# A change to a kernel

A Trainium2 kernel in raw Bass. Each change is traced through the code before it is run; then its result is given, and at the end why.

## The inputs

From the reference program:

~~~python
kernel_name = 'mk_conv_seq_d2_conv_nchw512_56f4fe'
~~~

The reference program's inputs, by name, type and shape:

~~~text
x: float32 [4, 512, 64, 64]
L0_conv_wq: float32 [512, 512]
L0_conv_wk: float32 [512, 512]
L0_conv_wv: float32 [512, 512]
L0_conv_dw_kernel: float32 [1536, 1, 5, 5]
L0_conv_pw_kernel: float32 [1536, 8, 1, 1]
L0_conv_proj_kernel: float32 [512, 1024, 1, 1]
L0_conv_bn_gamma: float32 [512]
L0_conv_bn_beta: float32 [512]
L0_conv_bn_mean: float32 [512]
L0_conv_bn_var: float32 [512]
L1_conv_w_branch: float32 [4, 128, 512]
L1_conv_b_branch: float32 [4, 128]
L1_conv_bn_gamma: float32 [4, 128]
L1_conv_bn_beta: float32 [4, 128]
L1_conv_w_att1: float32 [64, 512]
L1_conv_b_att1: float32 [64]
L1_conv_w_att2: float32 [512, 64]
L1_conv_b_att2: float32 [512]
L1_conv_w_fuse: float32 [512, 512]
L1_conv_b_fuse: float32 [512]
L1_conv_ln_gamma: float32 [512]
L1_conv_ln_beta: float32 [512]
~~~

## The kernel

This version passes the check below. Parts that the changes do not touch are left out, as marked.

~~~python
import itertools
from contextlib import ExitStack
import concourse.bass as bass
from concourse import mybir
F32 = mybir.dt.float32
F32R = mybir.dt.float32r
ALU = mybir.AluOpType
ACT = mybir.ActivationFunctionType
AX_X = mybir.AxisListType.X
P = 128
B, C, H, W = 4, 512, 64, 64
N = H * W
KT = C // P
HD = 8
HEADS = C // HD
HS = 4
SH = HEADS // HS
CH = 512
NCH = N // CH
CR = CH // W
KS = 5
HALO = KS // 2
TS = 4
PL = TS * TS
TG = (H + 2 * HALO) // TS
TN = TG * TG
TO = H // TS
TT = TO * TO
HV = TT // P
HT = P // TO
SHIFTS = [(a, b) for a in range(2) for b in range(2)]
M = HD * PL
NTAP = len(SHIFTS) * PL
# ... lines 34 to 43 left out
       "b_att2", "b_fuse", "ln_gamma", "ln_beta"]
def attention(nc, banks, io, dram):
    with ExitStack() as ctx:
        def sb(name, shape):
            return ctx.enter_context(nc.sbuf_tensor(name, shape, F32))
        def sem(name):
            return ctx.enter_context(nc.semaphore(name))
        XR, LR, TB = 2, 4, 4
        with nc.sbuf_tensor("x_sb", [P, XR, KT, CH], F32) as x_sb:
            pass
        x_lo = ctx.enter_context(nc.sbuf_tensor("x_lo", [P, XR, KT, CH], F32R))
        x_hi = ctx.enter_context(nc.sbuf_tensor("x_hi", [P, XR, KT, CH], F32R))
        with nc.sbuf_tensor("w_sb", [P, KT, 3, P], F32) as w_sb:
            pass
        w_lo = ctx.enter_context(nc.sbuf_tensor("w_lo", [P, KT, 3, P], F32R))
        w_hi = ctx.enter_context(nc.sbuf_tensor("w_hi", [P, KT, 3, P], F32R))
        taps = sb("taps", [P, 2, 3 * LR, GT])
        compact = sb("compact", [P, 2, CH])
        tiles = sb("tiles", [P, TB, 2, 3, TN])
        relu_q = sb("relu_q", [P, PL, TT])
        relu_c = sb("relu_c", [P, PL, TT])
        key_t = sb("key_t", [P, 2, 4, P])
        value_t = sb("value_t", [P, 2, 4, P + 1])
# ... lines 67 to 77 stand in the diff
        key_sum = sb("key_sum", [P, 1])
        den_sb = sb("den_sb", [P, CH])
        inverse = sb("inverse", [P, 2, CH])
        out_sb = sb("out_sb", [P, 2, CH])
        ident = sb("ident", [P, P])
        mask = sb("mask", [P, SH])
        const_loaded = sem("att_const_loaded")
        zeroed = sem("zeroed")
        zero_rows = sem("zero_rows_written")
        cleared = sem("att_cleared")
        x_loaded = [sem(f"x_loaded{i}") for i in range(XR)]
        x_rounded = sem("x_rounded")
        x_split = [sem("x_split_v"), sem("x_split_p")]
        w_loaded = sem("w_loaded")
        w_rounded = sem("w_rounded")
        w_split = sem("w_split")
        taps_loaded = [sem(f"taps_loaded{i}") for i in range(2)]
        compacted = sem("compacted")
        w_proj_loaded = sem("w_proj_loaded")
        qkv_ready = sem("qkv_ready")
        evac = [sem(f"{n}_evacuated") for n in "qkv"]
        tile_written = [sem(f"tile_written{i}") for i in range(TB)]
        turned = sem("turned")
        key_t_ready = sem("key_t_ready")
        value_t_ready = sem("value_t_ready")
        chunk_scored = sem("chunk_scored")
        scores_ready = sem("scores_ready")
        key_sum_ready = sem("key_sum_ready")
        scores_masked = sem("scores_masked")
        score_turned = sem("score_turned")
        score_t_ready = sem("score_t_ready")
        w_mixed = sem("w_mixed")
        bn_loaded = sem("bn_rows_loaded")
        bn_shifted = sem("bn_rows_shifted")
        bn_rooted = sem("bn_rows_rooted")
        bn_inverted = sem("bn_rows_inverted")
        w_out_ready = sem("w_out_ready")
        w_out_written = sem("w_out_written")
        sums_placed = sem("key_sums_placed")
        summed = sem("den_summed")
        den_written = sem("inverse_written")
        inverse_loaded = [sem(f"inverse_loaded{i}") for i in range(2)]
        den_evac = sem("den_evac")
        inverted = sem("inverted")
        divided = sem("divided")
        out_written = [sem(f"out_written{i}") for i in range(2)]
        tiles_loaded = [sem(f"tiles_loaded{i}") for i in range(LR)]
# ... lines 125 to 130 stand in the diff
        conv_q_loaded = sem("conv_q_loaded")
        T_Q, T_K, T_V = range(3)
        X_DVE, X_POOL = slice(0, KT - 1), slice(KT - 1, KT)
        KEY_BANK, VALUE_BANK, SCORE_BANK, DEN_BANK = banks[3], banks[4], banks[5], banks[6]
        CONV_BANKS = ((banks[0], banks[3]), (banks[1], banks[4]), (banks[2], banks[7]))
        W_BANKS = (banks[5], banks[7])
        def at(it, half, j):
            return 2 * NCH * it + NCH * half + j
        def pairs(eng, first, steady, final):
            first()
            with eng.Fori(0, IT - 1) as it:
                steady(it)
            final(IT - 1)
        def buffer(j):
            return j % 2 + 2 * (j // 4)
        def window(j, t):
            a, c = 1 - j // 4, 1 - j % 2
            return tiles[:, buffer(j), :, t, :].rearrange("p r (a c) -> p r a c", c=TG)[:, :, a:a + TO, c:c + TO]
        def chunk_of(bank):
            return bank[:, :].rearrange("p (r a c) -> p r a c", a=TO, c=TO)
        def plain_r(j):
            return TS * ((j // 2 + HALO) % TS) + HALO * (1 - j % 2)
        def rows(q, j):
            return q[:, :, 2 * TO * j:2 * TO * (j + 1)]
        with nc.Block() as block:
            @block.sync
            def _(sp):
# ... lines 158 to 163 left out
                def load_taps(it, n):
                    sp.dma_start(taps[:, n % 2, :, :].rearrange("p g t -> p (g t)"),
                                 io["taps"][it % HS][:, n * 3 * LR * GT:(n + 1) * 3 * LR * GT]).then_inc(taps_loaded[n % 2], 16)
# ... lines 167 to 176 left out
                def load_head(h):
                    sp.dma_start(loaded[:, h % LR, :, :].rearrange("p t s -> p (t s)"),
                                 dram["tiles"][h * HD:(h + 1) * HD].rearrange("i r n -> (i r) n")
                                 ).then_inc(tiles_loaded[h % LR], 16)
                def write_q(it, h):
                    sp.wait_ge(cevac[T_Q], SH * it + h + 1)
# ... lines 183 to 190 left out
                def load_inverse(it, half, j):
                    sp.wait_ge(divided, START + at(it, half, j) - 1)
                    sp.dma_start(inverse[:, j % 2, :],
                                 dram["inverse"][half][j * SH:(j + 1) * SH, None, :].to_broadcast([SH, HD, CH])
# ... lines 195 to 198 left out
                def plain(it, conv_of):
# ... lines 200 to 205 left out
                                for i in range(2):
                                    load_inverse(conv_of, 1, i)
                            if j >= 4:
                                for i in range(2 * j - 8, 2 * j - 6):
                                    spill(conv_of, 1, i)
                                    if i + 2 < NCH:
                                        load_inverse(conv_of, 1, i + 2)
                        if j + XR < NCH:
                            sp.wait_ge(qkv_ready, 3 * (NCH * it + j + 1))
                            load_x(it, j + XR)
                        write_tiles(it, j)
                        if conv_of is not None:
                            if j == 4:
                                write_w(conv_of, 1)
                            if j == 6:
                                load_w_proj(it, 0)
                    for n in range(TB):
                        sp.wait_ge(tile_written[n], 16 * START + 32 * (it + 1))
                    for h in range(LR):
                        load_head(h)
                def conv(it, last):
                    for h in range(SH):
                        write_q(it, h)
                        if h + LR < SH:
                            sp.wait_ge(columns_ready, SH * it + h + 1)
                            load_head(h + LR)
                        if h == 4 or h == 8 or (not last and h in (12, 15)):
                            n = {4: 2, 8: 3, 12: 4, 15: 5}[h]
                            sp.wait_ge(toeplitz_ready, SH * it + LR * (n - 1))
                            load_taps(it + n // 4, n % 4)
                        if not last and h == 1:
                            load_weights(it + 1)
                        if not last and h in (3, 5):
                            load_x(it + 1, h // 2 - 1)
                        if h == 6:
                            write_w(it, 0)
                        if h == 8:
                            load_w_proj(it, 1)
                        if h == 1:
                            write_inverse(it, 0)
                        if h == 2:
                            sp.wait_ge(den_written, 16 * START + 32 * it + 16)
                            for i in range(2):
                                load_inverse(it, 0, i)
                        if 5 <= h < NCH + 5:
                            spill(it, 0, h - 5)
                            if h - 3 < NCH:
                                load_inverse(it, 0, h - 3)
                    for i in range(2):
                        sp.wait_ge(q_written[i], 16 * START + 16 * (SH // 2) * (it + 1))
                    sp.wait_ge(divided, START + at(it, 0, 0))
                    sp.wait_ge(zero_rows, 32 * B)
                    sp.dma_start(relu_c[:, :, :],
                                 dram["conv_q"].rearrange("j (o r) s -> (j o) r s", o=HD)).then_inc(conv_q_loaded, 16)
                def first():
# ... lines 261 to 266 left out
                    sp.dma_start(mask[:, :], io["head_mask"]).then_inc(const_loaded, 16)
# ... lines 268 to 272 left out
                    for b in range(B):
                        for row in (0, H2 - 1):
                            sp.dma_start(dram["x2"][b].rearrange("m p n -> p m n")[:, :, row * W2:(row + 1) * W2],
                                         relu_c[:, 0:KT, 0:W2]).then_inc(zero_rows, 16)
# ... lines 277 to 296 left out
            def _(pe):
# ... lines 298 to 308 left out
                def turn(it, j):
# ... lines 310 to 312 left out
                    for t, bank in ((T_K, KEY_BANK), (T_V, VALUE_BANK)):
                        for n in range(4):
                            last = nc.tensor.matmul(bank[:, n * P:(n + 1) * P], compact[:, t - T_K, n * P:(n + 1) * P], ident[:, :],
                                                    start=True, stop=True, is_transpose=True)
                    last.then_inc(turned, 1)
                def score(it, j):
                    pe.wait_ge(key_t_ready, NCH * it + j + 1)
                    pe.wait_ge(value_t_ready, NCH * it + j + 1)
                    for n in range(4):
                        last = nc.tensor.matmul(SCORE_BANK[:, 0:P + 1], key_t[:, j % 2, n, :], value_t[:, j % 2, n, :],
                                                start=(j == 0 and n == 0), stop=(j == NCH - 1 and n == 3))
                    last.then_inc(chunk_scored, 1)
                def turn_scores(it, half):
                    pe.wait_ge(scores_masked, 2 * it + half + 1)
                    nc.tensor.matmul(W_BANKS[half][:, 0:P], score_n[:, :], ident[:, :],
                                     start=True, stop=True, is_transpose=True).then_inc(score_turned, 1)
                def mix_weights(it, half):
                    pe.wait_ge(score_t_ready, 2 * it + half + 1)
                    pe.wait_ge(w_proj_loaded, 32 * it + 16 * half + 16)
                    nc.tensor.matmul(W_BANKS[half][:, :], score_t[:, :], w_proj[:, :],
                                     start=True, stop=True).then_inc(w_mixed, 1)
                def denominate(it, half):
                    pe.wait_ge(sums_placed, 2 * it + half + 1)
                    if half == 0:
                        pe.wait_ge(evac[T_Q], NCH * (it + 1))
                    else:
# ... lines 339 to 345 stand in the diff
                    pe.wait_ge(w_split, it + 1)
                    for j in range(NCH):
                        qkv(it, j)
                        if conv_of is not None:
                            if j == 1:
                                turn_scores(conv_of, 1)
                            if j == 2:
                                mix_weights(conv_of, 1)
                            if j == 1:
                                denominate(conv_of, 1)
                        if j >= 2:
                            score(it, j - 2)
                        if j >= 1:
                            turn(it, j - 1)
                    score(it, NCH - 2)
                    turn(it, NCH - 1)
                    score(it, NCH - 1)
                    denominate(it, 0)
                def conv_head(it, h):
                    w = toeplitz[:, h % 2, :, :].rearrange("p t (d m) -> p t d m", m=M)
                    q_bank, k_bank, v_bank = (of[h % 2] for of in CONV_BANKS)
                    x_q = loaded[:, h % LR, T_Q, :].rearrange("p (a c) -> p a c", c=TG)
                    pe.wait_ge(tiles_loaded[h % LR], 16 * (SH // LR) * it + 16 * (h // LR) + 16)
                    pe.wait_ge(toeplitz_ready, SH * it + h + 1)
                    if h >= 2:
                        pe.wait_ge(cevac[T_Q], SH * it + h - 1)
                    for d, (a, b) in enumerate(SHIFTS):
# ... lines 373 to 388 stand in the diff
                    pe.wait_ge(key_t_ready, NCH * (it + 1))
                    pe.wait_ge(value_t_ready, NCH * (it + 1))
                    pe.wait_ge(w_out_ready, START + 2 * it)
                    for h in range(SH):
                        conv_head(it, h)
                        if h == 0:
                            turn_scores(it, 0)
                        if h == 1:
                            mix_weights(it, 0)
                    for t in range(3):
                        pe.wait_ge(cevac[t], SH * (it + 1))
                    pe.wait_ge(w_out_ready, START + 2 * it + 1)
                    for n in range(HV * PL):
                        last = nc.tensor.matmul(SCORE_BANK[:, 0:P + 1], ckey_t[:, n, :], cvalue_t[:, n, :],
                                                start=(n == 0), stop=(n == HV * PL - 1))
                    last.then_inc(scores_ready, 1)
                def first():
                    pe.wait_ge(const_loaded, 32)
                    plain(0, None)
                def steady(it):
                    conv(it)
                    plain(it + 1, it)
# ... lines 411 to 417 left out
            def _(act):
                def copy(to, source):
                    return nc.scalar.activation(to, source, ACT.Copy)
                def round_x(it, j):
                    act.wait_ge(x_loaded[j % XR], 16 * (NCH // XR) * it + 16 * (j // XR + 1))
                    for tiles_of in (X_POOL, X_DVE):
                        copy(x_hi[:, j % XR, tiles_of, :], x_sb[:, j % XR, tiles_of, :]).then_inc(x_rounded, 1)
                def query(it, j):
                    act.wait_ge(qkv_ready, 3 * NCH * it + 3 * j + T_Q + 1)
                    r = plain_r(j)
                    nc.scalar.activation(relu_q[:, r:r + 2, :].rearrange("p r s -> p (r s)"), banks[T_Q][:, :], ACT.Relu)
                    act.wait_ge(tile_written[buffer(j)], 16 * START + 32 * it + 16 * (j // 2 % 2))
                    copy(window(j, T_Q), chunk_of(banks[T_Q])).then_inc(evac[T_Q], 1)
                def key(it, j):
                    act.wait_ge(qkv_ready, 3 * NCH * it + 3 * j + T_K + 1)
                    copy(window(j, T_K), chunk_of(banks[T_K])).then_inc(evac[T_K], 1)
                def value_by_position(it, j):
                    act.wait_ge(turned, NCH * it + j + 1)
                    act.wait_ge(chunk_scored, NCH * it + max(j - 1, 0))
                    copy(value_t[:, j % 2, :, 0:P], VALUE_BANK[:, :].rearrange("p (n m) -> p n m", m=P)).then_inc(value_t_ready, 1)
                def scores_to_mix(it, half):
                    act.wait_ge(score_turned, 2 * it + half + 1)
                    copy(score_t[:, :], W_BANKS[half][:, 0:P]).then_inc(score_t_ready, 1)
                def plain(it, conv_of):
                    if conv_of is not None:
                        act.wait_ge(divided, START + at(conv_of, 1, 0))
                    for j in range(NCH):
                        if j >= 2:
                            value_by_position(it, j - 2)
                        if conv_of is not None:
                            if j == 2:
                                scores_to_mix(conv_of, 1)
# ... lines 450 to 455 stand in the diff
                def gather(it, h):
                    act.wait_ge(tiles_loaded[h % LR], 16 * (SH // LR) * it + 16 * (h // LR) + 16)
# ... lines 458 to 467 stand in the diff
                            gather(it, h + 1)
# ... lines 469 to 474 stand in the diff
                            round_x(it + 1, 0)
                        act.wait_ge(head_done, SH * it + h + 1)
                        to = cvalue_t[:, :, h * HD:(h + 1) * HD].rearrange("p (s r) o -> p s r o", s=HV)
                        copy(to, CONV_BANKS[T_V][h % 2][:, 0:HV * M].rearrange("p (s o r) -> p s r o", o=HD, r=PL)).then_inc(cevac[T_V], 1)
                def first():
                    round_x(0, 0)
                    act.wait_ge(bn_shifted, 1)
                    nc.scalar.activation(out_sb[:, 1, :], out_sb[:, 1, :], ACT.Sqrt).then_inc(bn_rooted, 1)
                    act.wait_ge(cleared, 3)
                    plain(0, None)
                def steady(it):
                    conv(it, False)
                    plain(it + 1, it)
                def final(it):
                    conv(it, True)
                    scores_to_mix(it, 1)
                pairs(act, first, steady, final)
            @block.vector
            def _(dve):
                def keys_by_position(it, j):
                    dve.wait_ge(turned, NCH * it + j + 1)
                    dve.wait_ge(chunk_scored, NCH * it + max(j - 1, 0))
                    nc.vector.tensor_scalar(key_t[:, j % 2, :, :].rearrange("p n m -> p (n m)"), KEY_BANK[:, :],
                                            0.0, None, ALU.max).then_inc(key_t_ready, 1)
                def mask_scores(it, half):
                    if half:
                        dve.wait_ge(scores_ready, it + 1)
                    else:
                        dve.wait_ge(chunk_scored, NCH * (it + 1))
# ... lines 504 to 513 stand in the diff
                                            SCORE_BANK[:, 0:P].rearrange("p (h d) -> p h d", d=HD),
                                            mask[:, :, None].to_broadcast([P, SH, HD]), ALU.mult).then_inc(scores_masked, 1)
                def split_x(it, j):
                    dve.wait_ge(x_rounded, 2 * NCH * it + 2 * j + 2)
                    nc.vector.tensor_tensor(x_lo[:, j % XR, X_DVE, :], x_sb[:, j % XR, X_DVE, :],
                                            x_hi[:, j % XR, X_DVE, :].bitcast(F32), ALU.subtract).then_inc(x_split[0], 1)
                def split_weights(it):
                    dve.wait_ge(w_loaded, 16 * (it + 1))
                    nc.vector.tensor_copy(w_hi[:, :, :, :], w_sb[:, :, :, :]).then_inc(w_rounded, 1)
                    dve.wait_ge(w_rounded, it + 1)
                    nc.vector.tensor_tensor(w_lo[:, :, :, :], w_sb[:, :, :, :], w_hi[:, :, :, :].bitcast(F32),
                                            ALU.subtract).then_inc(w_split, 1)
                def value(it, j):
                    dve.wait_ge(qkv_ready, 3 * NCH * it + 3 * j + T_V + 1)
                    dve.wait_ge(tile_written[buffer(j)], 16 * START + 32 * it + 16 * (j // 2 % 2))
                    nc.vector.tensor_copy(window(j, T_V), chunk_of(banks[T_V])).then_inc(evac[T_V], 1)
                def compress(it, j):
                    dve.wait_ge(turned, NCH * it + j)
                    for t in (T_K, T_V):
                        dve.wait_ge(evac[t], NCH * it + j + 1)
                        last = nc.vector.tensor_copy(
                            compact[:, t - T_K, :].rearrange("p (r a c) -> p r a c", a=TO, c=TO), window(j, t))
                    last.then_inc(compacted, 1)
                def invert(it, half):
                    dve.wait_ge(summed, 2 * it + half + 1)
                    dve.wait_ge(den_written, 16 * START + 16 * (2 * it + half))
                    nc.vector.tensor_scalar(den_sb[:, :], DEN_BANK[:, :], EPS_ATT, None, ALU.add).then_inc(den_evac, 1)
                    dve.wait_ge(den_evac, START + 2 * it + half + 1)
                    nc.vector.reciprocal(den_sb[:, :], den_sb[:, :]).then_inc(inverted, 1)
                def divide(it, half, j):
                    dve.wait_ge(inverse_loaded[j % 2], 16 * (NCH * it + NCH // 2 * half + j // 2) + 16)
                    dve.wait_ge(out_written[j % 2], 16 * START + 16 * (NCH * it + NCH // 2 * half + j // 2))
                    factor = inverse[:, j % 2, :].rearrange("p (y x s) -> p y x s", y=TS, x=TS)
                    q = rows((relu_q, relu_c)[half], j).rearrange("p (y x) s -> p y x s", x=TS)
                    image = out_sb[:, j % 2, :].rearrange("p (a y c x) -> p a y x c", y=TS, x=TS, c=TO)
                    for n in range(2):
                        last = nc.vector.tensor_tensor(image[:, n], q[:, :, :, n * TO:(n + 1) * TO],
                                                       factor[:, :, :, n * TO:(n + 1) * TO], ALU.mult)
                    last.then_inc(divided, 1)
                def mixed_weights(it, half):
# ... lines 554 to 559 stand in the diff
                            mixed_weights(conv_of, 1)
                        if j >= 2:
                            keys_by_position(it, j - 2)
                        if conv_of is not None:
                            if j == 2:
                                invert(conv_of, 1)
                            if j >= 4:
                                for i in range(2 * j - 8, 2 * j - 6):
                                    divide(conv_of, 1, i)
                        if j + 1 < NCH:
# ... lines 570 to 578 stand in the diff
                        dve.wait_ge(cready[T_K], SH * it + h + 1)
                        to = ckey_t[:, :, h * HD:(h + 1) * HD].rearrange("p (s r) o -> p s r o", s=HV)
# ... lines 581 to 586 stand in the diff
                            mixed_weights(it, 0)
                        if more and h == 7:
                            split_weights(it + 1)
                    if more:
                        split_x(it + 1, 0)
                    mask_scores(it, 1)
                def first():
                    for s in (divided, w_out_ready, den_evac):
                        dve.sem_inc(s, START)
                    nc.vector.memset(score_d[:, :], 0.0)
                    nc.vector.memset(relu_c[:, 0:KT, 0:W2], 0.0).then_inc(zeroed, 1)
                    split_weights(0)
                    split_x(0, 0)
                    dve.wait_ge(bn_loaded, 16)
                    nc.vector.tensor_scalar(out_sb[:, 1, :], out_sb[:, 1, :], EPS_BN, None, ALU.add).then_inc(bn_shifted, 1)
                    dve.wait_ge(bn_rooted, 1)
                    nc.vector.reciprocal(scale_row[:, :], out_sb[:, 1, :]).then_inc(bn_inverted, 1)
                    dve.wait_ge(bn_inverted, 1)
                    nc.vector.tensor_tensor(scale_row[:, :], scale_row[:, :], out_sb[:, 0, :], ALU.mult).then_inc(bn_inverted, 1)
                    nc.vector.memset(value_t[:, :, :, P:P + 1], 1.0)
                    nc.vector.memset(cvalue_t[:, :, P:P + 1], 1.0).then_inc(cleared, 1)
                    dve.wait_ge(cleared, 3)
# ... lines 609 to 612 left out
                    plain(it + 1, it)
                def final(it):
                    conv(it, False)
                    invert(it, 1)
                    mixed_weights(it, 1)
                    for j in range(NCH):
                        divide(it, 1, j)
                pairs(dve, first, steady, final)
            @block.gpsimd
            def _(pool):
                def split_x(it, j):
                    pool.wait_ge(x_rounded, 2 * NCH * it + 2 * j + 1)
                    nc.gpsimd.tensor_tensor(x_lo[:, j % XR, X_POOL, :], x_sb[:, j % XR, X_POOL, :],
                                            x_hi[:, j % XR, X_POOL, :].bitcast(F32), ALU.subtract).then_inc(x_split[1], 1)
                def build(it, h):
                    if h % LR == 0:
                        pool.wait_ge(taps_loaded[h // LR % 2], 32 * it + 16 * (h // LR // 2) + 16)
                    if h >= 2:
                        pool.wait_ge(head_done, SH * it + h - 1)
                    for t in range(3):
                        g = taps[:, h // LR % 2, 3 * (h % LR) + t, :]
                        tap = g[:, 0:NTAP].rearrange("p (d r) -> p d r", r=PL)[:, :, None, :].to_broadcast(
                            [P, len(SHIFTS), HD, PL])
# ... lines 636 to 641 stand in the diff
                    for j in range(NCH):
                        if j + 1 < NCH:
                            split_x(it, j + 1)
                        if j in (3, 5):
                            build(it, j // 2 - 1)
                def conv(it, last):
                    for h in range(2, SH):
                        build(it, h)
                    if not last:
                        split_x(it + 1, 0)
                def first():
                    split_x(0, 0)
                    for n in range(2):
                        nc.gpsimd.memset(tiles[:, 2 * n:2 * n + 2, :, :, :].rearrange("p b r t s -> p (b r t s)"), 0.0).then_inc(cleared, 1)
                    plain(0)
                def steady(it):
                    conv(it, False)
                    plain(it + 1)
                def final(it):
                    conv(it, True)
                pairs(pool, first, steady, final)
def edges(nc, banks, io, dram, out):
    with ExitStack() as ctx:
        def sb(name, shape):
            return ctx.enter_context(nc.sbuf_tensor(name, shape, F32))
        def sem(name):
            return ctx.enter_context(nc.semaphore(name))
        XR = CR + 2
        LAG = 3
        HALF = TILES // 2
        PIX = CR * W2
# ... lines 673 to 721 left out
        names = ["side", "smooth", "dx", "diag", "rows", "sobel_v", "sobel_h", "vert", "cross",
# ... lines 723 to 775 left out
        with nc.Block() as block:
            @block.sync
            def _(sp):
# ... lines 779 to 798 left out
                def load_rows(b, j, k, written=None):
                    used = START + chunk(b, j)
                    rows = dram["x2"][b][k][:, bass.ds(j * PIX, XR * W2)]
# ... lines 802 to 807 left out
                    sp.dma_start(xb[:, k, :], rows).then_inc(xb_loaded[k], 16)
# ... lines 809 to 816 left out
                def step(pj, mj, slot, prev_p, prev_m, fresh):
                    rows = mj is not None and not fresh
                    if rows:
# ... lines 820 to 830 left out
                    if rows:
# ... lines 832 to 873 left out
            def _(pe):
# ... lines 875 to 918 left out
                def drain(p, b):
                    pass
# ... lines 921 to 1044 left out
            def _(dve):
                def start():
# ... lines 1047 to 1059 left out
                    nc.vector.tensor_tensor(scale[:, :], scale[:, :], v("bn0_gamma"), ALU.mult).then_inc(scaled, 1)
                    dve.wait_ge(scaled, 2)
                    nc.vector.tensor_tensor(root[:, :], scale[:, :], shift[:, :], ALU.mult).then_inc(rooted, 1)
                    dve.wait_ge(rooted, 2)
                    nc.vector.tensor_tensor(shift[:, :], v("bn0_beta"), root[:, :], ALU.subtract).then_inc(scaled, 1)
                    nc.vector.tensor_scalar(bn_scale[:, :], v("bn1_gamma"), float((1.0 + EPS_BN) ** -0.5), None,
                                            ALU.mult).then_inc(ready, 1)
                    dve.wait_ge(ready, 2)
                    nc.vector.tensor_tensor(bn_shift[:, :], bn_scale[:, :], v("b_branch"), ALU.mult).then_inc(ready, 1)
# ... lines 1069 to 1071 left out
                    nc.vector.tensor_scalar(z_shift[:, :], v("b_fuse"), banks[4][:, 0:1], None, ALU.subtract).then_inc(ready, 1)
                    nc.vector.tensor_reduce(row_sum[:, :], w_fuse[:, :, :], AX_X, ALU.add).then_inc(ready, 1)
                    dve.wait_ge(ready, 6)
                    nc.vector.tensor_scalar(row_sum[:, :], row_sum[:, :], 1.0 / C, None, ALU.mult).then_inc(ready, 1)
                    dve.wait_ge(ready, 7)
                    for k in range(KT):
                        nc.vector.tensor_scalar(w_fuse[:, k, :], w_fuse[:, k, :], row_sum[:, k:k + 1], None,
                                                ALU.subtract).then_inc(ready, 1)
# ... lines 1080 to 1088 left out
                def stencils(b, j, k):
# ... lines 1090 to 1096 left out
                    nc.vector.tensor_tensor(dx, x[:, :, 2:W2], x[:, :, 0:W], ALU.subtract).then_inc(done["dx"], 1)
                    dve.wait_ge(done["side"], n)
                    nc.vector.scalar_tensor_tensor(out=smooth, in0=x[:, :, 1:W + 1], scalar=2.0, in1=side,
                                                   op0=ALU.mult, op1=ALU.add).then_inc(done["smooth"], 1)
                    dve.wait_ge(done["dx"], n)
                    dve.wait_ge(branched, START + n - 2)
                    nc.vector.tensor_tensor(maps_of[:, 2, :, :], dx[:, 2:XR, :], dx[:, 0:CR, :], ALU.subtract).then_inc(done["diag"], 1)
                    nc.vector.tensor_tensor(sobel_h[:, s, :, :], dx[:, 2:XR, :], dx[:, 0:CR, :], ALU.add).then_inc(done["rows"], 1)
# ... lines 1105 to 1108 left out
                    nc.vector.tensor_tensor(sobel_v[:, s, :, :], smooth[:, 2:XR, :], smooth[:, 0:CR, :],
                                            ALU.subtract).then_inc(done["sobel_v"], 1)
                    if k >= 1:
                        sums(n - 1, 1 - s, 1)
                    dve.wait_ge(done["rows"], n)
                    nc.vector.scalar_tensor_tensor(out=sobel_h[:, s, :, :], in0=dx[:, 1:XR - 1, :], scalar=2.0,
                                                   in1=sobel_h[:, s, :, :], op0=ALU.mult, op1=ALU.add).then_inc(done["sobel_h"], 1)
# ... lines 1116 to 1119 left out
                    nc.vector.scalar_tensor_tensor(out=maps_of[:, 1, :, :], in0=x[:, 1:XR - 1, 1:W + 1], scalar=-4.0,
                                                   in1=maps_of[:, 1, :, :], op0=ALU.mult, op1=ALU.add).then_inc(xb_used[k], 1)
                def add_residual(p, j, slot, ms):
                    c = chunk(p, j)
                    dve.wait_ge(x_loaded[slot], 8 * chunk(p, j) + (16 - 8 * slot))
                    for m in ms:
                        dve.wait_ge(projected, KT * c + m + 1)
                        to = x_out[:, slot, m, :].rearrange("p (r w) -> p r w", w=W2)[:, :, 1:W + 1]
                        nc.vector.scalar_tensor_tensor(out=to, in0=P_BANKS[m][:, :].rearrange("p (r w) -> p r w", w=W),
                                                       scalar=shift[:, m:m + 1], in1=to,
# ... lines 1130 to 1144 left out
                def norm(b, j, m):
# ... lines 1146 to 1149 left out
                    nc.vector.scalar_tensor_tensor(out=centred[:, j % 2, m, :], in0=Z_BANKS[n % len(Z_BANKS)][:, :],
                                                   scalar=z_shift[:, m:m + 1], in1=rstd,
                                                   op0=ALU.add, op1=ALU.mult).then_inc(normed, 1)
# ... lines 1153 to 1156 left out
                def fusion(b, last_image):
# ... lines 1158 to 1160 left out
                    nc.vector.tensor_scalar(pooled[:, :], row_sum[:, :], 1.0 / N, None, ALU.mult).then_inc(pooled_ready, 1)
                    dve.wait_ge(gate_ready, KT * (b + 1))
                    for k in range(KT):
                        nc.vector.tensor_scalar(w_image[:, k, :], w_fuse[:, k, :], gate[:, k:k + 1], None,
                                                ALU.mult).then_inc(image_ready, 1)
# ... lines 1166 to 1177 left out
            def _(pool):
                def start():
                    pool.sem_inc(out_ready, START)
                def step(pj, mj, slot, prev_p, prev_m, fresh):
                    pass
                def drain(p, b):
                    pass
# ... lines 1185 to 1193 left out
def program(nc, io, out):
    dram = {
# ... lines 1196 to 1198 left out
        "conv_q": nc.dram_tensor("conv_q_dram", [SH, M, TT], F32, kind="Internal").ap(),
        "att": nc.dram_tensor("att_dram", [B, TILES, P, N], F32, kind="Internal").ap(),
        "x2": nc.dram_tensor("x2_dram", [B, KT, P, H2 * W2], F32, kind="Internal").ap(),
    }
    with ExitStack() as ctx:
        banks = [ctx.enter_context(nc.psum_tensor(f"bank{i}", [P, CH], F32)) for i in range(8)]
        attention(nc, banks, io, dram)
        edges(nc, banks, io, dram, out)
def kernel(x, L0_conv_wq, L0_conv_wk, L0_conv_wv, L0_conv_dw_kernel, L0_conv_pw_kernel, L0_conv_proj_kernel,
# ... lines 1208 to 1217 left out
    wide = np.pad(dw, ((0, 0), (0, 0), (TS - 1, TS - 1), (TS - 1, TS - 1)))
    tap = np.empty((HD, TS, TS, NG, GT), np.float32)
    for n, (sy, sx, oy, ox) in enumerate(itertools.product(range(2), range(2), range(TS), range(TS))):
        top, left = TS * sy - oy + TS - 1, TS * sx - ox + TS - 1
        tap[:, :, :, :, n] = wide[:, :, top:top + TS, left:left + TS].transpose(1, 2, 3, 0)
    tap[:, :, :, :, NTAP:] = a(L0_conv_pw_kernel).reshape(NG, HD, HD).transpose(2, 0, 1)[:, None, None]
    tiled = a(x).reshape(B, C, TO, TS, TO, TS).transpose(0, 1, 3, 5, 2, 4)
# ... lines 1225 to 1228 left out
    arrays = {
        "wT": w.reshape(HS, SH, 3, HD, KT, P).transpose(0, 5, 4, 2, 1, 3).reshape(HS, P, KT * 3 * P),
        "x_pad": np.pad(a(x), ((0, 0), (0, 0), (1, 1), (1, 1))).reshape(B, C, H2 * W2),
        "x_tiled": tiled.reshape(B, C, N),
        "taps": tap.reshape(P, HS, 3 * SH * GT).transpose(1, 0, 2),
# ... lines 1234 to 1242 left out
        "head_mask": np.kron(np.eye(SH, dtype=np.float32), np.ones((HD, 1), np.float32)),
# ... lines 1244 to 1253 left out
~~~

## The check

Each version is built for the chip and then run in the instruction-level simulator with its race detector on. The run must end, and the outputs must be finite and agree with the reference within bounds. A version can fail by a data race, a semaphore race, a deadlock, NaN or inf, wrong values, a read of memory that it has not written, or a refusal by the build. The simulator fills memory that was never written with NaN and refuses most reads of bytes that still belong to an earlier tile.

## Change 1, to the kernel above

~~~diff
--- before.py
+++ after.py
@@ -67,11 +67,18 @@
         ckey_t = sb("ckey_t", [P, HV * PL, P])
         cvalue_t = sb("cvalue_t", [P, HV * PL, P + 1])
         loaded = sb("loaded", [P, LR, 3, TN])
-        columns = sb("columns", [P, 2, 2, HV + 1, TG * HT])
-        toeplitz = sb("toeplitz", [P, 2, 3, len(SHIFTS) * M])
+        with nc.sbuf_tensor("columns", [P, 2, 2, HV + 1, TG * HT], F32) as columns:
+            pass
+        columns_lo = ctx.enter_context(nc.sbuf_tensor("columns_lo", [P, 2, 2, HV + 1, TG * HT], F32R))
+        columns_hi = ctx.enter_context(nc.sbuf_tensor("columns_hi", [P, HV + 1, TG * HT], F32R))
+        with nc.sbuf_tensor("toeplitz", [P, 2, 3, len(SHIFTS) * M], F32) as toeplitz:
+            pass
+        tk_lo = ctx.enter_context(nc.sbuf_tensor("tk_lo", [P, 2, 3, len(SHIFTS) * M], F32R))
+        tk_hi = ctx.enter_context(nc.sbuf_tensor("tk_hi", [P, len(SHIFTS) * M], F32R))
         q_stage = sb("q_stage", [M, 2, TT])
-        score_n = sb("score_n", [P, P])
-        score_d = sb("score_d", [P, NCH * P])
+        with nc.sbuf_tensor("score_n", [P, P], F32) as score_n:
+            pass
+        score_d = sb("score_d", [P, 2 * P - SH])
         score_t = sb("score_t", [P, P])
         w_proj = sb("w_proj_part", [P, C])
         scale_row = sb("scale_row", [P, C])
@@ -125,6 +132,11 @@
         columns_ready = sem("columns_ready")
         head_done = sem("head_done")
         toeplitz_ready = sem("toeplitz_ready")
+        tk_built = sem("toeplitz_k_built")
+        tk_rounded = sem("toeplitz_k_rounded")
+        tk_split = sem("toeplitz_k_split")
+        k_rounded = sem("k_columns_rounded")
+        k_split = sem("k_columns_split")
         cready = [sem(f"conv_{n}_ready") for n in "qk"]
         cevac = [sem(f"conv_{n}_evacuated") for n in "qkv"]
         q_written = [sem(f"q_written{i}") for i in range(2)]
@@ -339,7 +351,7 @@
                         pe.wait_ge(conv_q_loaded, 16 * (it + 1))
                     pe.wait_ge(den_evac, START + 2 * it + half)
                     for j in range(NCH):
-                        last = nc.tensor.matmul(DEN_BANK[:, :], score_d[:, j * P:(j + 1) * P], rows((relu_q, relu_c)[half], j),
+                        last = nc.tensor.matmul(DEN_BANK[:, :], score_d[:, P - SH * (j + 1):2 * P - SH * (j + 1)], rows((relu_q, relu_c)[half], j),
                                                 start=(j == 0), stop=(j == NCH - 1))
                     last.then_inc(summed, 1)
                 def plain(it, conv_of):
@@ -373,16 +385,28 @@
                         last = nc.tensor.matmul(q_bank[0:M, 0:TT], w[:, T_Q, d, :], x_q[:, a:a + TO, b:b + TO],
                                                 start=(d == 0), stop=(d == len(SHIFTS) - 1))
                     last.then_inc(cready[T_Q], 1)
+                    pe.wait_ge(k_split, SH * it + h + 1)
+                    pe.wait_ge(tk_split, SH * it + h + 1)
+                    if h >= 2:
+                        pe.wait_ge(cevac[T_K], SH * it + h - 1)
+                    for v in range(HV):
+                        for d, (a, b) in enumerate(SHIFTS):
+                            to, reach = k_bank[:, v * M:(v + 1) * M], slice(a * HT, (a + TO) * HT)
+                            high, low = columns_hi[:, v + b, reach], columns_lo[:, h % 2, 0, v + b, reach]
+                            wide, narrow = tk_hi[:, d * M:(d + 1) * M], tk_lo[:, h % 2, T_K, d * M:(d + 1) * M]
+                            nc.tensor.matmul(to, high, wide, start=(d == 0), stop=False)
+                            nc.tensor.matmul(to, high, narrow, start=False, stop=False)
+                            last = nc.tensor.matmul(to, low, wide, start=False, stop=(d == len(SHIFTS) - 1))
+                    last.then_inc(cready[T_K], 1)
                     pe.wait_ge(columns_ready, SH * it + h + 1)
-                    for t, bank in ((T_K, k_bank), (T_V, v_bank)):
-                        if h >= 2:
-                            pe.wait_ge(cevac[t], SH * it + h - 1)
-                        for v in range(HV):
-                            for d, (a, b) in enumerate(SHIFTS):
-                                last = nc.tensor.matmul(bank[:, v * M:(v + 1) * M],
-                                                        columns[:, h % 2, t - T_K, v + b, a * HT:(a + TO) * HT],
-                                                        w[:, t, d, :], start=(d == 0), stop=(d == len(SHIFTS) - 1))
-                        last.then_inc(cready[T_K] if t == T_K else head_done, 1)
+                    if h >= 2:
+                        pe.wait_ge(cevac[T_V], SH * it + h - 1)
+                    for v in range(HV):
+                        for d, (a, b) in enumerate(SHIFTS):
+                            last = nc.tensor.matmul(v_bank[:, v * M:(v + 1) * M],
+                                                    columns[:, h % 2, T_V - T_K, v + b, a * HT:(a + TO) * HT],
+                                                    w[:, T_V, d, :], start=(d == 0), stop=(d == len(SHIFTS) - 1))
+                    last.then_inc(head_done, 1)
                 def conv(it):
                     for t in range(3):
                         pe.wait_ge(evac[t], NCH * (it + 1))
@@ -450,6 +474,9 @@
                         query(it, j)
                         if j + 1 < NCH:
                             round_x(it, j + 1)
+                        if j == 5:
+                            act.wait_ge(head_done, SH * it)
+                            round_taps(it, 0)
                         key(it, j)
                     value_by_position(it, NCH - 2)
                     value_by_position(it, NCH - 1)
@@ -458,10 +485,22 @@
                     if h >= 2:
                         act.wait_ge(head_done, SH * it + h - 1)
                     for v in range(HV + 1):
-                        last = copy(columns[:, h % 2, :, v, :].rearrange("p t (a v) -> p t a v", v=HT),
-                                    loaded[:, h % LR, T_K:, :].rearrange("p t (a c) -> p t a c", c=TG)[:, :, :, v:v + TO - 1:HV])
+                        last = copy(columns[:, h % 2, T_V - T_K, v, :].rearrange("p (a v) -> p a v", v=HT),
+                                    loaded[:, h % LR, T_V, :].rearrange("p (a c) -> p a c", c=TG)[:, :, v:v + TO - 1:HV])
                     last.then_inc(columns_ready, 1)
+                def round_k(it, h):
+                    act.wait_ge(tiles_loaded[h % LR], 16 * (SH // LR) * it + 16 * (h // LR) + 16)
+                    if h >= 1:
+                        act.wait_ge(cready[T_K], SH * it + h)
+                    for v in range(HV + 1):
+                        last = copy(columns_hi[:, v, :].rearrange("p (a v) -> p a v", v=HT),
+                                    loaded[:, h % LR, T_K, :].rearrange("p (a c) -> p a c", c=TG)[:, :, v:v + TO - 1:HV])
+                    last.then_inc(k_rounded, 1)
+                def round_taps(it, h):
+                    act.wait_ge(tk_built, SH * it + h + 1)
+                    copy(tk_hi[:, :], toeplitz[:, h % 2, T_K, :]).then_inc(tk_rounded, 1)
                 def conv(it, last):
+                    round_k(it, 0)
                     gather(it, 0)
                     for h in range(SH):
                         if h + 1 < SH:
@@ -469,6 +508,9 @@
                         act.wait_ge(cready[T_Q], SH * it + h + 1)
                         act.wait_ge(q_written[h % 2], 16 * START + 16 * (SH // 2 * it + h // 2))
                         nc.scalar.activation(q_stage[:, h % 2, :], CONV_BANKS[T_Q][h % 2][0:M, 0:TT], ACT.Relu).then_inc(cevac[T_Q], 1)
+                        if h + 1 < SH:
+                            round_k(it, h + 1)
+                            round_taps(it, h + 1)
                         if h == 1:
                             scores_to_mix(it, 0)
                         if not last and h == SH - 2:
@@ -504,10 +546,7 @@
                     nc.vector.tensor_copy(key_sum[:, :], SCORE_BANK[:, P:P + 1]).then_inc(key_sum_ready, 1)
                     dve.wait_ge(key_sum_ready, 2 * it + half + 1)
                     dve.wait_ge(den_evac, START + 2 * it + half)
-                    apart, last = P + SH, (NCH - 1) * (P + SH)
-                    nc.vector.tensor_scalar(score_d[:, 0:last].rearrange("p (j s) -> p j s", s=apart)[:, :, 0:SH],
-                                            mask[:, None, :].to_broadcast([P, NCH - 1, SH]), key_sum[:, 0:1], None, ALU.mult)
-                    nc.vector.tensor_scalar(score_d[:, last:last + SH], mask[:, :], key_sum[:, 0:1], None,
+                    nc.vector.tensor_scalar(score_d[:, P - SH:P], mask[:, :], key_sum[:, 0:1], None,
                                             ALU.mult).then_inc(sums_placed, 1)
                     dve.wait_ge(score_turned, 2 * it + half)
                     nc.vector.tensor_tensor(score_n[:, :].rearrange("p (h d) -> p h d", d=HD),
@@ -554,6 +593,18 @@
                     dve.wait_ge(bn_inverted, 2)
                     dve.wait_ge(w_mixed, 2 * it + half + 1)
                     nc.vector.tensor_tensor(w_proj[:, :], W_BANKS[half][:, :], scale_row[:, :], ALU.mult).then_inc(w_out_ready, 1)
+                def split_k(it, h):
+                    dve.wait_ge(k_rounded, SH * it + h + 1)
+                    for v in range(HV + 1):
+                        last = nc.vector.tensor_tensor(
+                            columns_lo[:, h % 2, 0, v, :].rearrange("p (a v) -> p a v", v=HT),
+                            loaded[:, h % LR, T_K, :].rearrange("p (a c) -> p a c", c=TG)[:, :, v:v + TO - 1:HV],
+                            columns_hi[:, v, :].bitcast(F32).rearrange("p (a v) -> p a v", v=HT), ALU.subtract)
+                    last.then_inc(k_split, 1)
+                def split_taps(it, h):
+                    dve.wait_ge(tk_rounded, SH * it + h + 1)
+                    nc.vector.tensor_tensor(tk_lo[:, h % 2, T_K, :], toeplitz[:, h % 2, T_K, :], tk_hi[:, :].bitcast(F32),
+                                            ALU.subtract).then_inc(tk_split, 1)
                 def plain(it, conv_of):
                     for j in range(NCH):
                         if j == 4 and conv_of is not None:
@@ -570,9 +621,12 @@
                             split_x(it, j + 1)
                         value(it, j)
                         compress(it, j)
+                        if j == 6:
+                            split_taps(it, 0)
                     keys_by_position(it, NCH - 2)
                     keys_by_position(it, NCH - 1)
                     mask_scores(it, 0)
+                    split_k(it, 0)
                     invert(it, 0)
                 def conv(it, more):
                     for h in range(SH):
@@ -581,6 +635,9 @@
                         nc.vector.tensor_scalar(
                             to, CONV_BANKS[T_K][h % 2][:, 0:HV * M].rearrange("p (s o r) -> p s r o", o=HD, r=PL), 0.0, None,
                             ALU.max).then_inc(cevac[T_K], 1)
+                        if h + 1 < SH:
+                            split_k(it, h + 1)
+                            split_taps(it, h + 1)
                         if 4 <= h < NCH + 4:
                             divide(it, 0, h - 4)
                         if h == 3:
@@ -636,6 +693,8 @@
                         point = g[:, NTAP:GT][:, None, :, None].to_broadcast([P, len(SHIFTS), HD, PL])
                         last = nc.gpsimd.tensor_tensor(
                             toeplitz[:, h % 2, t, :].rearrange("p (d o r) -> p d o r", o=HD, r=PL), tap, point, ALU.mult)
+                        if t == T_K:
+                            last.then_inc(tk_built, 1)
                     last.then_inc(toeplitz_ready, 1)
                 def plain(it):
                     pool.wait_ge(head_done, SH * it)
~~~

### Trace

1. The diff in order.
 - Allocation: `columns` and `toeplitz` become released names, with `columns_lo` and `tk_lo` (same shapes, F32R) behind them, and single-buffered `columns_hi`, `tk_hi` are new. `score_n` becomes a released name. `score_d` shrinks from 1024 to `2 * P - SH` columns.
 - Semaphores: `tk_built`, `tk_rounded`, `tk_split`, `k_rounded`, `k_split`.
 - `denominate`: stationary operand is a sliding window of `score_d`.
 - `conv_head`: K is three F32R products into `k_bank`; V keeps `columns_ready`, `cevac[T_V]`, `head_done`.
 - ACT: `round_taps(it, 0)` at j == 5, `gather` copies V only, `round_k` and `round_taps` per head.
 - DVE: `mask_scores` writes one `score_d` block; `split_k`, `split_taps` added.
 - Pool: `tk_built` after the T_K tensor.

2. Constants. HEADS = 64, SH = 16, NCH = 8, TG = 17, TO = 16, TT = 256, HV = 2, HT = 8, M = 128. New bytes per partition: `columns_hi` 3*136*4 = 1632, `tk_hi` 512*4 = 2048. Saved: `score_d` 4096 - 960 = 3136, `score_n` 512, and 32 remain as net growth. That growth is negligible.

3. Released names. The file uses `with nc.sbuf_tensor("x_sb", ...) as x_sb: pass` followed by `x_lo`, and then writes `x_lo` as `x_sb - x_hi`: a released tensor shares its bytes with the next allocation. `columns`/`columns_lo` and `toeplitz`/`tk_lo` are equal in shape. K uses index 0 of `columns_lo`, V index 1 of `columns`, so they are disjoint. `tk_lo[:, h % 2, T_K]` replaces `toeplitz[:, h % 2, T_K]` element for element after `tk_hi` has been read from it. These two aliases are sound by layout.

4. Does the tap chain order correctly? Pool increments `tk_built` for head h; ACT waits `SH*it+h+1`, copies to `tk_hi`, increments `tk_rounded`; DVE waits and subtracts, increments `tk_split`; PE waits that. For h = 0, 1, 15 the values are 1, 2, 16. `tk_hi` is single: `round_taps(it, h+1)` follows `round_k(it, h+1)`, whose `act.wait_ge(cready[T_K], SH * it + h + 1)` covers PE's reads of head h. For `round_taps(it, 0)`, `head_done >= SH*it` covers the previous image. Pool's rebuild for h + 2 waits `head_done` h + 1, after the reads of head h. This chain closes.

5. Is there a deadlock? Head 0: ACT `round_k(it,0)` needs `tiles_loaded`, which the sync queue gives after `plain`; DVE `split_k(it,0)` stands after `mask_scores(it,0)`, so its own evacuations have been issued. Head 1: ACT increments `cevac[T_Q]` for head 0, then waits `cready[T_K]` = 1, which PE gives after `k_split` 1 and `tk_split` 1. Those come from work already queued. `tk_built` 1 comes from Pool's `build` at j == 3, before ACT's j == 5. No cycle appears.

6. K matmuls. `columns_hi[:, v + b, reach]` spans 128 columns at a = 0 (0:128) and a = 1 (8:136). The output is 128 columns at v*128. start is on d = 0's first product only, stop on the last. With v = 1, its start clears the bits of the bank, but v = 0's group is already complete, and the Trainium skill's PSUM page says a clear takes bits and not data. Values stand.

7. Sliding window of `score_d`. j = 0 reads 112:240, with the block 112:128 at output rows 0:16. j = 7 reads 0:128, with the block at rows 112:128. This is right if every column outside 112:128 is zero, as `nc.vector.memset(score_d[:, :], 0.0)` makes it at the start.

8. Does anything else write those bytes? `score_n` is now released just before `score_d = sb("score_d", [P, 2 * P - SH])`. By step 3 the 512 bytes of `score_n[:, 0:128]` are `score_d[:, 0:128]`. `mask_scores` ends with a `tensor_tensor` into `score_n[:, :]`, all 16*8 = 128 columns, incrementing `scores_masked`. So it overwrites the freshly placed block 112:128 and the zeros 0:112.

9. Is that write ordered against the reader? For it = 0, half = 0:
 - DVE writes `score_d[:, 112:128]` and increments `sums_placed` to 1.
 - DVE then does `dve.wait_ge(score_turned, 0)`, which passes at once, and writes `score_n`.
 - PE, in `denominate(0, 0)`, waits `sums_placed >= 1`, `evac[T_Q] >= 8` and `den_evac >= START`, then reads `score_d` windows, 0:128 among them.

 Nothing makes PE wait for the `score_n` write there: `scores_masked` is waited only in `turn_scores`, called in `conv` later. Nothing makes DVE wait for PE: `summed` is waited in `invert`, after `mask_scores`. PE's read and DVE's write on the same bytes are unordered. The overview page of the Trainium skill calls unsynced concurrent access to one memory a real hazard between engines.

10. Half 1 at it = 0: `score_turned` is 1 and the wait is for 1, so `score_turned` orders the transpose read, and nothing that PE issues after that transpose. `denominate(0, 1)` again waits `sums_placed` 2 and not the mask. The same pair is unordered. Even on a lucky order, the scores in columns 0:112 would enter the denominator, since no second memset of `score_d` is printed.

11. Another place: who frees `loaded[:, h % LR]`? `load_head(h + LR)` waits `columns_ready` h + 1 and, inside `write_q`, `cevac[T_Q]` h + 1. Formerly `gather` on ACT was the reader of K and V. Now DVE's `split_k(it, h)` also reads `loaded[:, h % LR, T_K]`. Take h = 0: `cevac[T_Q]` 1 needs only the Q matmuls, which PE issues before `pe.wait_ge(k_split, 1)`. ACT's `round_k(0,0)` and `gather(0,0)` precede it, DVE's `split_k` does not. `write_q`'s tail is partly left out, but the printed waits do not cover that read. So the load of head 4 into slot 0 has a second unordered pair.

12. Weighing. Aliasing by layout, tap chain, queues and accumulation hold. The `score_n`/`score_d` overlap gives unordered PE and DVE accesses at the first image, on every schedule, before any output could be compared; wrong denominators would be the result behind it. The `loaded` pair is a second race. A data race is expected to be reported first.

Verdict before the run: it fails with a data race (chance of passing: 3 in 100).

### Result

The version read memory that it had not written, or went out of bounds.

~~~text
RuntimeError: Attempt to read data for sbuf tensor score_d (id: 30) accessed memory that's potentially conflicting with
  - score_n (line 79, 
~~~

## Trying a fix

Step 8 found it: `score_n`, which the message places at line 79, is released just before `score_d`, so `mask_scores` overwrites bytes that `denominate` reads. The cut message agrees. Released before `score_t`, it shares bytes safely. Step 11's `loaded` reuse also needs a `k_split` wait.

~~~diff
--- before.py
+++ after.py
@@ -77,7 +77,7 @@
         tk_hi = ctx.enter_context(nc.sbuf_tensor("tk_hi", [P, len(SHIFTS) * M], F32R))
         q_stage = sb("q_stage", [M, 2, TT])
+        score_d = sb("score_d", [P, 2 * P - SH])
         with nc.sbuf_tensor("score_n", [P, P], F32) as score_n:
             pass
-        score_d = sb("score_d", [P, 2 * P - SH])
         score_t = sb("score_t", [P, P])
         w_proj = sb("w_proj_part", [P, C])
@@ -241,4 +241,5 @@
                         if h + LR < SH:
                             sp.wait_ge(columns_ready, SH * it + h + 1)
+                            sp.wait_ge(k_split, SH * it + h + 1)
                             load_head(h + LR)
                         if h == 4 or h == 8 or (not last and h in (12, 15)):
~~~

`score_t` is written only after `score_turned`, and `mixed_weights` waits `w_mixed` before the next `mask_scores`, so both directions of the new sharing are ordered. Space does not grow; a separate `score_n` would add 512 bytes to a nearly full memory. The `k_split` wait needs only `split_k(it, h)`, whose earlier divisions use loads already issued, so no cycle appears. Left-out lines and the new float32r path remain the risk. Chance of passing: 86 in 100.

The patched version passed the check.

The pass confirms that the `score_n`/`score_d` overlap was the reported fault; the patched version was not run on a chip. The move cures it and keeps the byte sharing. The `k_split` wait follows from printed waits, but no run tested it alone. It gives up an overlap: the load of head `h + LR` now waits for DVE. "nearly full memory" rests partly on left-out lines. The printed code shows no other place to mend.

## Why change 1 failed

By the check text, most reads of bytes that still belong to an earlier tile are refused, and it sets no condition on the order of the write and the read. Before the change `score_n = sb("score_n", [P, P])` kept its own bytes, so no write to it could reach `score_d`.

A chip would be harmed too (not run): masked scores would stand where `denominate` needs zeros, giving wrong denominators.

The trace in hindsight. Steps 8 to 10 reached the cause; step 12 misranked it: "A data race is expected to be reported first". It assumed that the unordered pair decides the report. Step 10 held the contrary fact, "the scores in columns 0:112 would enter the denominator", but step 12 ranked it behind the race.

Step 10 is also false where it says of half 1 "The same pair is unordered": in `plain`, PE calls `turn_scores(conv_of, 1)`, which waits for `scores_masked`, before `denominate(conv_of, 1)`, so that read follows both `score_n` writes. By half 1 those columns hold `score_n` data on every schedule, since the one printed rewrite is `score_d[:, P - SH:P]`. The check text names a read of bytes still belonging to an earlier tile as its own failure, and here that failure was reported, not the race. The cut message does not say which half's read was refused.

The 32-byte growth in step 2 recounts correctly. Step 11's second fault, `load_head` overwriting `loaded` while `split_k` may still read it, follows from the printed waits, though the end of `write_q` is left out, and no run reported it.

To carry over. When a buffer is released so that the next allocation takes its bytes, list each write under the old name and each later read under the new one. In the simulator most reads that follow a write under the old name, with no rewrite of all their bytes under the new name between them, are refused even when the two are ordered, so weigh such a read as a failure of its own beside a race on the same bytes.
